# Windowed-attention row maximum: the mask addition and its constants, from score matmuls to vector reduction and shift row

A Trainium2 kernel in raw Bass, reviewed for correctness before it was run.

## The reference

~~~python
import numpy as np
import jax
import jax.numpy as jnp
def _softmax(x, axis=-1):
    return jax.nn.softmax(x, axis=axis)
def _gelu(x):
    return jax.nn.gelu(x, approximate=True)
def _silu(x):
    return jax.nn.silu(x)
def _sigmoid(x):
    return jax.nn.sigmoid(x)
def _layernorm(x, axis=-1, eps=1e-05):
    m = jnp.mean(x, axis=axis, keepdims=True)
    v = jnp.var(x, axis=axis, keepdims=True)
    return (x - m) / jnp.sqrt(v + eps)
def _scatter_add(tgt, idx, src, axis=0):
    return tgt.at[idx].add(src)
def _segment_sum(src, seg, n):
    return jax.ops.segment_sum(src, seg, n)
kernel_name = 'mk_seq_preln_d1_jaxref_r8_788ef5'
def setup_inputs(seed: int=0):
    np.random.seed(seed)
    _w = jnp.asarray
    def _L0_attn_setup():
        import jax, jax.numpy as jnp
        import numpy as np
        DIM = 256
        N_HEADS = 16
        HEAD_DIM = DIM // N_HEADS
        WINDOW = 32
        B, S = (2, 256)
        key = jax.random.key(seed)
        kx, kq, kk, kv, ko = jax.random.split(key, 5)
        bound = 1.0 / np.sqrt(DIM)
        x = jax.random.normal(kx, (B, S, DIM), dtype=jnp.float32)
        wq = jax.random.uniform(kq, (DIM, DIM), jnp.float32, -bound, bound)
        wk = jax.random.uniform(kk, (DIM, DIM), jnp.float32, -bound, bound)
        wv = jax.random.uniform(kv, (DIM, DIM), jnp.float32, -bound, bound)
        wo = jax.random.uniform(ko, (DIM, DIM), jnp.float32, -bound, bound)
        return {'x': x, 'wq': wq, 'wk': wk, 'wv': wv, 'wo': wo}
    _L0_attn_in = _L0_attn_setup()
    def _L0_ffn_setup():
        import jax, jax.numpy as jnp
        import numpy as np
        HIDDEN = 256
        INTER = 1024
        COMPRESSION = 128.9
        def _n_ctrl(out_size, in_size):
            return max(16, int(out_size * in_size / COMPRESSION))
        def _catmull_rom_grid(n_ctrl, n_samples):
            t = np.linspace(0.0, n_ctrl - 1.0, n_samples, dtype=np.float64)
            i = np.clip(np.floor(t).astype(np.int64), 0, n_ctrl - 2)
            f = (t - i).astype(np.float32)
            idx = np.stack([np.clip(i + k, 0, n_ctrl - 1) for k in (-1, 0, 1, 2)], axis=0)
            return (jnp.asarray(idx.astype(np.int32)), jnp.asarray(f))
        def spline_reconstruct(control_points, out_size, in_size):
            n = out_size * in_size
            idx, f = _catmull_rom_grid(control_points.shape[0], n)
            p0, p1, p2, p3 = (control_points[idx[0]], control_points[idx[1]], control_points[idx[2]], control_points[idx[3]])
            f2 = f * f
            f3 = f2 * f
            w = 0.5 * (2.0 * p1 + (p2 - p0) * f + (2.0 * p0 - 5.0 * p1 + 4.0 * p2 - p3) * f2 + (3.0 * p1 - p0 - 3.0 * p2 + p3) * f3)
            return w.reshape(out_size, in_size)
        key = jax.random.key(seed)
        k0, k1, k2, k3 = jax.random.split(key, 4)
        hidden_states = jax.random.normal(k0, (4, 256, HIDDEN), dtype=jnp.float32)
        gate_cp = jax.random.normal(k1, (_n_ctrl(INTER, HIDDEN),), dtype=jnp.float32) * 0.02
        up_cp = jax.random.normal(k2, (_n_ctrl(INTER, HIDDEN),), dtype=jnp.float32) * 0.02
        down_cp = jax.random.normal(k3, (_n_ctrl(HIDDEN, INTER),), dtype=jnp.float32) * 0.02
        return {'hidden_states': hidden_states, 'gate_cp': gate_cp, 'up_cp': up_cp, 'down_cp': down_cp}
    _L0_ffn_in = _L0_ffn_setup()
    _d = {'L0_attn_x': _L0_attn_in['x'], 'L0_attn_wq': _L0_attn_in['wq'], 'L0_attn_wk': _L0_attn_in['wk'], 'L0_attn_wv': _L0_attn_in['wv'], 'L0_attn_wo': _L0_attn_in['wo'], 'L0_ffn_gate_cp': _L0_ffn_in['gate_cp'], 'L0_ffn_up_cp': _L0_ffn_in['up_cp'], 'L0_ffn_down_cp': _L0_ffn_in['down_cp']}
    _x0 = _d['L0_attn_x']
    _d['L0_attn_x'] = jax.random.normal(jax.random.fold_in(jax.random.key(seed), 1), (16, 256, 256), dtype=_x0.dtype)
    del _x0
    return _d
def reference(L0_attn_x, L0_attn_wq, L0_attn_wk, L0_attn_wv, L0_attn_wo, L0_ffn_gate_cp, L0_ffn_up_cp, L0_ffn_down_cp):
    def _L0_attn_ref(x, wq, wk, wv, wo):
        import jax, jax.numpy as jnp
        import numpy as np
        DIM = 256
        N_HEADS = 16
        HEAD_DIM = DIM // N_HEADS
        WINDOW = 32
        B, S = (2, 256)
        b, s, d = x.shape
        scale = HEAD_DIM ** (-0.5)
        q = (x @ wq.T).reshape(b, s, N_HEADS, HEAD_DIM)
        k = (x @ wk.T).reshape(b, s, N_HEADS, HEAD_DIM)
        v = (x @ wv.T).reshape(b, s, N_HEADS, HEAD_DIM)
        scores = jnp.einsum('bihd,bjhd->bhij', q, k) * scale
        idx = jnp.arange(s)
        mask = idx[None, :] - idx[:, None] > WINDOW // 2
        scores = jnp.where(mask[None, None, :, :], -jnp.inf, scores)
        attn = jax.nn.softmax(scores, axis=-1)
        out = jnp.einsum('bhij,bjhd->bihd', attn, v).reshape(b, s, d)
        return out @ wo.T
    def _L0_ffn_ref(hidden_states, gate_cp, up_cp, down_cp):
        import jax, jax.numpy as jnp
        import numpy as np
        HIDDEN = 256
        INTER = 1024
        COMPRESSION = 128.9
        def _n_ctrl(out_size, in_size):
            return max(16, int(out_size * in_size / COMPRESSION))
        def _catmull_rom_grid(n_ctrl, n_samples):
            t = np.linspace(0.0, n_ctrl - 1.0, n_samples, dtype=np.float64)
            i = np.clip(np.floor(t).astype(np.int64), 0, n_ctrl - 2)
            f = (t - i).astype(np.float32)
            idx = np.stack([np.clip(i + k, 0, n_ctrl - 1) for k in (-1, 0, 1, 2)], axis=0)
            return (jnp.asarray(idx.astype(np.int32)), jnp.asarray(f))
        def spline_reconstruct(control_points, out_size, in_size):
            n = out_size * in_size
            idx, f = _catmull_rom_grid(control_points.shape[0], n)
            p0, p1, p2, p3 = (control_points[idx[0]], control_points[idx[1]], control_points[idx[2]], control_points[idx[3]])
            f2 = f * f
            f3 = f2 * f
            w = 0.5 * (2.0 * p1 + (p2 - p0) * f + (2.0 * p0 - 5.0 * p1 + 4.0 * p2 - p3) * f2 + (3.0 * p1 - p0 - 3.0 * p2 + p3) * f3)
            return w.reshape(out_size, in_size)
        gate_w = spline_reconstruct(gate_cp, INTER, HIDDEN)
        up_w = spline_reconstruct(up_cp, INTER, HIDDEN)
        down_w = spline_reconstruct(down_cp, HIDDEN, INTER)
        gate = jnp.einsum('bsh,ih->bsi', hidden_states, gate_w)
        up = jnp.einsum('bsh,ih->bsi', hidden_states, up_w)
        inter = jax.nn.silu(gate) * up
        return jnp.einsum('bsi,hi->bsh', inter, down_w)
    x = L0_attn_x
    x = x + _L0_attn_ref(_layernorm(x, axis=-1), L0_attn_wq, L0_attn_wk, L0_attn_wv, L0_attn_wo)
    x = x + _L0_ffn_ref(_layernorm(x, axis=-1), L0_ffn_gate_cp, L0_ffn_up_cp, L0_ffn_down_cp)
    return x
_drawn_inputs = setup_inputs
def setup_inputs(seed=0):
    import zlib
    import numpy as np
    out = dict(_drawn_inputs(seed))
    spreads = {}
    factors = {'L0_attn_wq': 4.059, 'L0_attn_wk': 3.93, 'L0_ffn_up_cp': 3.12, 'L0_ffn_down_cp': 3.291}
    for name, (base, spread) in spreads.items():
        noise = np.random.default_rng([zlib.crc32(name.encode()), seed]).standard_normal(out[name].shape)
        drawn = base * np.exp(spread * noise) if base else spread * noise
        out[name] = jnp.asarray(drawn.astype(out[name].dtype))
    for name, factor in factors.items():
        out[name] = (out[name] * factor).astype(out[name].dtype)
    return out
~~~

## The kernel before

This version passed the check below.

~~~python
from contextlib import ExitStack
import numpy as np
import concourse.bass as bass
from concourse import mybir
F32 = mybir.dt.float32
F32R = mybir.dt.float32r
BF16 = mybir.dt.bfloat16
ALU = mybir.AluOpType
ACT = mybir.ActivationFunctionType
AX = mybir.AxisListType
B, S, D = 16, 256, 256
H, DH = 16, 16
INTER = 1024
WINDOW = 32
AHEAD = WINDOW // 2
EPS = 1e-5
SCALE = DH ** -0.5
NEG = -1e30
SEQS = 2
T = SEQS * S
TURNS = B // SEQS
TT = T // 128
KB = D // 128
IB = INTER // 128
NP = H // 2
NG = H // 4
J1 = 128 - AHEAD
W1 = S - J1
W0 = 128 + AHEAD
SW = S + W1
STACK = 64
MROW = 3 * DH
DMA = 16
COMPRESSION = 128.9
NW = INTER * D
NC = max(16, int(NW / COMPRESSION))
NQ = NW // 128
TAPS, POWERS = 5, 4
CHUNKS = 3 * NQ // 512
def spline_grid():
    step = (NC - 1.0) / (NW - 1.0)
    first = np.clip(np.floor(np.arange(NQ) * 128 * step).astype(np.int64), 0, NC - 2)
    psi = np.arange(NQ) * 128 * step - first - 1.0
    return step, first, psi
STEP, FIRST, PSI = spline_grid()
COLUMNS = (np.arange(NQ).reshape(INTER, KB).T.reshape(-1), np.arange(NQ).reshape(D, IB).T.reshape(-1))
COLUMNS = (COLUMNS[0], COLUMNS[0], COLUMNS[1])
def spline_tables():
    p = np.arange(128) * STEP
    smooth = 0.5 * np.array([[0, 0, 2, 0, 0], [0, -1, 0, 1, 0], [-1, 4, -5, 2, 0], [-1, 3, -3, 1, 0]], np.float64)
    jump = 0.5 * np.array([[1, -2, 0, 2, -1], [1, -4, 6, -4, 1]], np.float64)
    binomial = ((1, 0, 0, 0), (1, 1, 0, 0), (1, 2, 1, 0), (1, 3, 3, 1))
    rows = np.zeros((3, 32, 2, 128), np.float64)
    for r in range(TAPS):
        for j in range(POWERS):
            for part, table in ((0, jump), (1, smooth)):
                for k in range(j, len(table)):
                    rows[:, r * POWERS + j, part] += table[k, r] * binomial[k][j] * p ** (k - j)
    rows[2] *= 0.5
    powers = np.zeros((3, 32, NQ), np.float64)
    for m in range(3):
        for j in range(POWERS):
            powers[m, j:TAPS * POWERS:POWERS] = PSI[COLUMNS[m]] ** j
    over = np.maximum(PSI[None, :] + p[:, None], 0.0) ** 2
    return (rows.reshape(96, -1).astype(np.float32), powers.reshape(96, -1).astype(np.float32),
            over.astype(np.float32))
PERIOD = 62.0
def steps_of_turn():
    out = [("x", 0, -59), ("la", 0, -55), ("la", 1, -53.5), ("lb", 0, -53), ("lb", 1, -52),
           ("zt", 0, -50), ("zt", 1, -48.5), ("ld", 0, -31), ("mt", 0, -5.5), ("ld", 1, -2.5), ("v", 0, 2),
           ("v", 1, 3.5), ("xr", 0, 8), ("xr", 1, 20), ("mt", 1, 25.5)]
    out += [("qk", i, -45 + 3 * i) for i in range(4)]
    for s in range(SEQS):
        out += [("s1", s * NP + p, 31 * s - 26 + 2.6 * p) for p in range(NP)]
        out += [("sc", s * NP + p, 31 * s + 3.9 * p) for p in range(NP)]
        out += [("ot", 2 * s, 31 * s + 34), ("ot", 2 * s + 1, 31 * s + 35.2), ("on", s, 31 * s + 38),
                ("wo", s, 31 * s + 41), ("ma", s, 31 * s + 43.5), ("mb", s, 31 * s + 45.5)]
    out += [("av", g, 7.8 * g + 8.1) for g in range(2 * NG)]
    out += [("z2", 0, 77.5), ("z2", 1, 80)]
    out += [("ga", ib, 83 + 3.7 * ib) for ib in range(IB)]
    out += [("up", ib, 84.85 + 3.7 * ib) for ib in range(IB)]
    out += [("ic", ib, 86.4 + 3.7 * ib) for ib in range(IB)]
    out += [("dn", i, 116 + 2.9 * i) for i in range(2 * TT)]
    out += [("y", 0, 128.5), ("y", 1, 140)]
    return out
def all_steps():
    out = [(t * PERIOD + at, what, t, n) for t in range(TURNS) for what, n, at in steps_of_turn()]
    out += [(-70, "raw", 0, 0), (-51, "split", 0, 0), (-47, "tap", 0, 0)]
    out += [((-33, -30.5, -28)[u] if u < 3 else -27 + 6.5 * (u - 2), "ws", 0, u) for u in range(CHUNKS)]
    return [i[1:] for i in sorted(out, key=lambda i: i[0])]
STEPS = all_steps()
def count_steps():
    seen, out = {}, {}
    for what, t, n in STEPS:
        seen[what] = seen.get(what, 0) + 1
        out[what, t, n] = seen[what]
    return out
COUNT = count_steps()
def nth(what, t, n):
    return COUNT[what, t, n] if t >= 0 else 0
RING = ("zt", "qk", "v", "mt", "av", "ot", "on", "wo", "z2", "ga", "up", "dn")
PAIRS = ("s1", "sc", "ws")
def places(kinds, banks):
    at = {i: k for k, i in enumerate(STEPS)}
    free, had, bank, before = [-1] * banks, [None] * banks, {}, {}
    for k, (what, t, n) in enumerate(STEPS):
        if what in kinds and not (what == "dn" and n % 4):
            b = min(range(banks), key=lambda i: free[i])
            assert free[b] < k, (what, t, n)
            bank[what, t, n], before[what, t, n] = b, had[b]
            had[b] = what, t, n
            free[b] = at["y", t, n // 4] if what == "dn" else k
    return bank, before
RING_BANK, RING_BEFORE = places(RING, 4)
PAIR_BANK, PAIR_BEFORE = places(PAIRS, 2)
BEFORE = {**RING_BEFORE, **PAIR_BEFORE}
def build(nc, x, wqk, wv, wo, points, powers, rows, over, ident, identb, upper, out):
    ctx = ExitStack()
    with ctx:
        def sb(name, shape, dt=F32):
            return ctx.enter_context(nc.sbuf_tensor(name, shape, dt))
        def sem(name):
            return ctx.enter_context(nc.semaphore(name))
        ID = sb("ID", [128, 128])
        IDB = sb("IDB", [128, 128], BF16)
        UP = sb("UP", [128, 256], BF16)
        WQKh = sb("WQKh", [128, KB, 2 * D], F32R)
        WQKl = sb("WQKl", [128, KB, 2 * D], F32R)
        WV = sb("WV", [128, KB, 2 * D], F32R)
        WO = sb("WO", [128, KB, 2 * D], F32R)
        WGUh = sb("WGUh", [128, 2, KB, INTER], F32R)
        WGUl = sb("WGUl", [128, 2, KB, INTER], F32R)
        WD = sb("WD", [128, IB, 2 * D], F32R)
        X = sb("X", [128, TT, D])
        X1 = [sb(f"X1{i}", [128, TT, D]) for i in range(2)]
        Z = sb("Z", [128, TT, D])
        ST, MV, VE, RSTD = ([sb(f"{n}{i}", [128, TT] + w) for i in range(2)]
                            for n, w in (("ST", [6]), ("MV", [2]), ("VE", []), ("RSTD", [])))
        HALF = sb("HALF", [128, SEQS])
        ZT = sb("ZT", [128, 2, KB, T], F32R)
        YT = sb("YT", [128, 2, KB, T], F32R)
        OTT = sb("OTT", [128, 2, KB, S], F32R)
        QM = sb("QM", [128, SEQS, NP, S], F32R)
        KS = sb("KS", [128, SEQS, NP, S], F32R)
        QKS = [sb(f"QKS{i}", [128, 2, T], F32R) for i in range(3)]
        V = sb("V", [128, TT, H, 2, DH])
        M = sb("M", [128, SEQS, 2, H])
        P = sb("P", [128, 2, 4, SW])
        OT = sb("OT", [128, NG, S])
        R = sb("R", [128, TT, H])
        MT = sb("MT", [H, S], F32R)
        STAGED = [q[:, :, :] for q in QKS] + [
            X[:, :, :].rearrange("p j d -> p (j d)").rearrange("p (a t) -> p a t", a=2).bitcast(F32R)]
        RAW = P[:, :, :, :].rearrange("p a b c -> p (a b c)")
        with ExitStack() as early:
            TAP = early.enter_context(nc.sbuf_tensor("TAP", [96, NQ], F32))
            POWER = early.enter_context(nc.sbuf_tensor("POWER", [96, NQ], F32))
            OVER = early.enter_context(nc.sbuf_tensor("OVER", [128, NQ], F32))
            W = early.enter_context(nc.sbuf_tensor("W", [128, 4, 512], F32))
            ROWS = early.enter_context(nc.sbuf_tensor("ROWS", [96, 2, 128], F32))
        IN = sb("IN", [128, IB, 2, T], F32R)
        GU = sb("GU", [128, 2, T])
        ring = [ctx.enter_context(nc.psum_tensor(f"ring{i}", [128, 512], F32)) for i in range(4)]
        pairs = [ctx.enter_context(nc.psum_tensor(f"pair{i}", [128, 2, 512], F32)) for i in range(2)]
        const_loaded, raw_loaded, points_loaded, x_loaded = map(sem, (
            "const_loaded", "raw_loaded", "points_loaded", "x_loaded"))
        qk_loaded, m_loaded = ([sem(f"{n}{s}") for s in range(SEQS)] for n in ("qk_loaded", "m_loaded"))
        xr_loaded, y_stored = ([[sem(f"{n}{i}{s}") for s in range(SEQS)] for i in range(2)]
                               for n in ("xr_loaded", "y_stored"))
        filled, raw_high, raw_low, tapped, ws_over, ws_sum, ws_high, ws_low = map(sem, (
            "filled", "raw_high", "raw_low", "tapped", "ws_over", "ws_sum", "ws_high", "ws_low"))
        zt_made, qk_made, v_made, s1_made, mt_made, sc_made, av_made, ot_made, on_made, wo_made, z2_made = map(sem, (
            "zt_made", "qk_made", "v_made", "s1_made", "mt_made", "sc_made", "av_made", "ot_made", "on_made",
            "wo_made", "z2_made"))
        ga_made, up_made, dn_made, ws_made = map(sem, ("ga_made", "up_made", "dn_made", "ws_made"))
        zt_high, qk_high, v_done, exp_done, av_done, on_high, z2_high, tanh_done, in_high = map(sem, (
            "zt_high", "qk_high", "v_done", "exp_done", "av_done", "on_high", "z2_high", "tanh_done", "in_high"))
        zt_low, qk_low, max_done, mt_done, recip_done, ot_done, on_low, wo_done, z2_low, ga_done, up_done, y_done = map(
            sem, ("zt_low", "qk_low", "max_done", "mt_done", "recip_done", "ot_done", "on_low", "wo_done", "z2_low",
                  "ga_done", "up_done", "y_done"))
        stats_done, mean_done, var_done, rstd_done, norm_done = ([sem(f"{n}{i}") for i in range(2)] for n in (
            "stats_done", "mean_done", "var_done", "rstd_done", "norm_done"))
        sel_done, in_low = map(sem, ("sel_done", "in_low"))
        N_QK, N_M = 12 * DMA, 2 * DMA
        def emptied(step):
            what, t, n = step
            if what == "dn":
                return y_done, nth("y", t, n // 4)
            done = {"zt": zt_low, "qk": qk_low, "v": v_done, "mt": mt_done, "av": av_done, "ot": ot_done, "on": on_low,
                    "wo": wo_done, "z2": z2_low, "ga": ga_done, "up": up_done, "s1": max_done, "sc": exp_done,
                    "ws": ws_sum}[what]
            return done, nth(*step)
        def bank(what, t, n):
            return ring[RING_BANK[what, t, n - n % 4 if what == "dn" else n]]
        def pair(what, t, n):
            return pairs[PAIR_BANK[what, t, n]]
        def halves(bk):
            return bk[:].rearrange("p (k t) -> p k t", k=2)
        def seq(buf, part, s):
            return buf[:, part, :, s * S:(s + 1) * S]
        def raw(i, n):
            return RAW[:, i * KB * D:(i + n) * KB * D].rearrange("p (k c) -> p k c", k=KB)
        def spline_part(u, part):
            m, j = divmod(u, 4)
            if m < 2:
                return (WGUh, WGUl)[part][:, m, j // 2, j % 2 * 512:(j % 2 + 1) * 512]
            return WD[:, 2 * j:2 * j + 2, part * D:(part + 1) * D]
        def spline_over(u):
            m, j = divmod(u, 4)
            if m < 2:
                return OVER[:].rearrange("p (o k) -> p k o", k=KB)[:, j // 2, j % 2 * 512:(j % 2 + 1) * 512]
            return OVER[:].rearrange("p (h i) -> p i h", i=IB)[:, 2 * j:2 * j + 2, :]
        def shaped(ap, u):
            return ap if u < 8 else ap.rearrange("p (a n) -> p a n", a=2)
        block = ctx.enter_context(nc.Block())
        @block.sync
        def _(sp):
            def tokens(dram, t, s, n):
                a = t * T + s * S
                return dram[a:a + n, :].rearrange("(j p) d -> p j d", p=128)
            for what, t, n in STEPS:
                if what == "raw":
                    sp.dma_start(X[:], tokens(x, 0, 0, T)).then_inc(x_loaded, DMA)
                    sp.dma_start(ID[:], ident).then_inc(const_loaded, DMA)
                    sp.dma_start(raw(0, 2), wqk.rearrange("(k p) c -> p k c", p=128)).then_inc(raw_loaded, DMA)
                    sp.dma_start(raw(2, 1), wv.rearrange("(k p) c -> p k c", p=128)).then_inc(raw_loaded, DMA)
                    sp.dma_start(raw(3, 1), wo.rearrange("(k p) c -> p k c", p=128)).then_inc(raw_loaded, DMA)
                    for dst, src in ((IDB, identb), (UP, upper)):
                        sp.dma_start(dst[:], src).then_inc(const_loaded, DMA)
                    for dst, src in ((TAP, points), (POWER, powers), (OVER, over)):
                        sp.dma_start(dst[:], src).then_inc(points_loaded, DMA)
                    sp.dma_start(ROWS[:], rows.rearrange("r (a p) -> r a p", a=2)).then_inc(points_loaded, DMA)
                elif what == "x" and t:
                    if t:
                        sp.wait_ge(zt_made, nth("zt", t - 1, 1))
                    if t:
                        sp.wait_ge(qk_loaded[0], N_QK * t)
                    if t:
                        sp.wait_ge(qk_loaded[1], N_QK * t)
                    sp.dma_start(X[:], tokens(x, t, 0, T)).then_inc(x_loaded, DMA)
                elif what == "ld":
                    sp.wait_ge(filled, 4)
                    if t:
                        sp.wait_ge(sc_made, nth("sc", t - 1, n * NP + NP - 1))
                    sp.wait_ge(qk_low, nth("qk", t, 3))
                    for i in range(4):
                        w, a = divmod(i, 2)
                        hi, lo = (STAGED[i][:, part, n * S:(n + 1) * S].bitcast(F32) for part in range(2))
                        dst, parts = ((QM, (hi, lo, hi)), (KS, (hi, hi, lo)))[w]
                        for k, src in enumerate(parts):
                            r = STACK * a + DH * k
                            sp.dma_start(dst[r:r + DH, n, :, :].bitcast(F32), src).then_inc(qk_loaded[n], DMA)
                elif what == "mt":
                    sp.wait_ge(mt_done, nth("mt", t, n))
                    for a in range(2):
                        r = STACK * a + MROW
                        sp.dma_start(QM[r:r + 1, n, :, :].bitcast(F32),
                                     MT[a * NP:(a + 1) * NP, :].bitcast(F32)).then_inc(m_loaded[n], DMA)
                elif what == "xr":
                    if t >= 2:
                        sp.wait_ge(y_stored[t % 2][n], DMA * (t // 2))
                    sp.dma_start(X1[t % 2][:, 2 * n:2 * n + 2, :], tokens(x, t, n, S)).then_inc(xr_loaded[t % 2][n], DMA)
                elif what == "y":
                    sp.wait_ge(y_done, nth("y", t, n))
                    sp.dma_start(tokens(out, t, n, S), X1[t % 2][:, 2 * n:2 * n + 2, :]).then_inc(y_stored[t % 2][n], DMA)
            for i in range(2):
                for s in range(SEQS):
                    sp.wait_ge(y_stored[i][s], DMA * TURNS // 2)
        @block.gpsimd
        def _(pool):
            nc.gpsimd.memset(HALF[:], -0.5).then_inc(filled, 1)
            pool.wait_ge(filled, 1)
            nc.gpsimd.memset(KS[32:64, :, :, :].bitcast(F32), 1.0).then_inc(filled, 1)
            pool.wait_ge(filled, 2)
            nc.gpsimd.memset(KS[96:128, :, :, :].bitcast(F32), 1.0).then_inc(filled, 1)
            pool.wait_ge(filled, 3)
            nc.gpsimd.memset(V[:, :, :, 1, :], 1.0).then_inc(filled, 1)
            pool.wait_ge(filled, 4)
            for what, t, n in STEPS:
                if what in ("la", "ma"):
                    i = 0 if what == "la" else 1
                    j = slice(2 * n, 2 * n + 2)
                    pool.wait_ge(var_done[i], nth(what, t, n))
                    nc.gpsimd.tensor_tensor(RSTD[i][:, j], VE[i][:, j], HALF[:], ALU.pow).then_inc(rstd_done[i], 1)
                elif what == "ws":
                    pool.wait_ge(ws_high, n + 1)
                    nc.gpsimd.tensor_tensor(spline_part(n, 1), shaped(W[:, n % 4, :], n), spline_part(n, 0).bitcast(F32),
                                            ALU.subtract).then_inc(ws_low, 1)
                elif what == "sc" and n % 2:
                    k = n // 2 % 2
                    pool.wait_ge(exp_done, nth("sc", t, n))
                    nc.gpsimd.affine_select(out=P[:, k, :, 0:J1], in_=P[:, k, :, 0:J1], pattern=[[0, 4], [1, J1]],
                                            compare_op=ALU.is_ge, fill=0.0, base=AHEAD,
                                            channel_multiplier=-1).then_inc(sel_done, 1)
                    nc.gpsimd.affine_select(out=P[:, k, :, S:S + 128], in_=P[:, k, :, S:S + 128],
                                            pattern=[[0, 4], [1, 128]], compare_op=ALU.is_ge, fill=0.0,
                                            base=J1 + AHEAD - 128, channel_multiplier=-1).then_inc(sel_done, 1)
                elif what == "ic":
                    pool.wait_ge(in_high, nth("ic", t, n))
                    nc.gpsimd.tensor_tensor(IN[:, n, 1, :], GU[:, n % 2, :], IN[:, n, 0, :].bitcast(F32),
                                            ALU.subtract).then_inc(in_low, 1)
        @block.scalar
        def _(act):
            copy = lambda dst, src: nc.scalar.activation(dst, src, ACT.Copy)
            for what, t, n in STEPS:
                if what == "split":
                    act.wait_ge(raw_loaded, 3 * DMA)
                    copy(WQKh[:], raw(0, 2)).then_inc(raw_high, 1)
                    copy(WV[:, :, 0:D], raw(2, 1)).then_inc(raw_high, 1)
                    copy(WO[:, :, 0:D], raw(3, 1)).then_inc(raw_high, 1)
                elif what == "ws":
                    act.wait_ge(ws_sum, n + 1)
                    copy(spline_part(n, 0), shaped(W[:, n % 4, :], n)).then_inc(ws_high, 1)
                elif what == "zt":
                    act.wait_ge(zt_made, nth("zt", t, n))
                    if t:
                        act.wait_ge(v_made, nth("v", t - 1, 1))
                    copy(seq(ZT, 0, n), halves(bank(what, t, n))).then_inc(zt_high, 1)
                elif what == "qk":
                    act.wait_ge(qk_made, nth("qk", t, n))
                    if t:
                        act.wait_ge(qk_loaded[0], N_QK * t)
                    if t:
                        act.wait_ge(qk_loaded[1], N_QK * t)
                    copy(STAGED[n][:, 0, :], bank(what, t, n)[:]).then_inc(qk_high, 1)
                elif what == "v":
                    act.wait_ge(filled, 4)
                    act.wait_ge(v_made, nth("v", t, n))
                    if t:
                        act.wait_ge(av_made, nth("av", t - 1, 2 * NG - 1))
                    for j in range(2):
                        i = copy(V[:, 2 * n + j, :, 0, :],
                                 bank(what, t, n)[:, j * D:(j + 1) * D].rearrange("p (h c) -> p h c", c=DH))
                    i.then_inc(v_done, 1)
                elif what == "sc":
                    g = n // 2
                    act.wait_ge(sc_made, nth("sc", t, n))
                    if n % 2 == 0 and (g >= 2 or t):
                        act.wait_ge(av_made, nth("av", t, g - 2) if g >= 2 else nth("av", t - 1, 2 * NG - 2 + g))
                    if t == 0 and n == 0:
                        act.wait_ge(raw_low, 3)
                    nc.scalar.activation(P[:, g % 2, 2 * (n % 2):2 * (n % 2) + 2, :], pair(what, t, n)[:, :, 0:SW],
                                         ACT.Exp, scale=SCALE).then_inc(exp_done, 1)
                elif what == "av":
                    act.wait_ge(av_made, nth("av", t, n))
                    if n == 0:
                        if t:
                            act.wait_ge(ot_made, nth("ot", t - 1, 3))
                    elif n == NG:
                        act.wait_ge(ot_made, nth("ot", t, 1))
                    copy(OT[:, n % NG, :], bank(what, t, n)[:, 0:S]).then_inc(av_done, 1)
                elif what == "on":
                    act.wait_ge(on_made, nth("on", t, n))
                    if t + n:
                        act.wait_ge(wo_made, nth("wo", t, 0) if n else nth("wo", t - 1, 1))
                    copy(OTT[:, 0, :, :], halves(bank(what, t, n))).then_inc(on_high, 1)
                elif what == "z2":
                    act.wait_ge(z2_made, nth("z2", t, n))
                    if t:
                        act.wait_ge(up_made, nth("up", t - 1, IB - 1))
                    copy(seq(YT, 0, n), halves(bank(what, t, n))).then_inc(z2_high, 1)
                elif what == "ga":
                    act.wait_ge(ga_made, nth("ga", t, n))
                    if t or n >= 2:
                        act.wait_ge(in_low, nth("ic", t, n - 2) if n >= 2 else nth("ic", t - 1, IB - 2 + n))
                    nc.scalar.activation(GU[:, n % 2, :], bank(what, t, n)[:], ACT.Tanh, scale=0.5).then_inc(tanh_done, 1)
                elif what == "ic":
                    act.wait_ge(up_done, nth("up", t, n))
                    if t:
                        act.wait_ge(dn_made, nth("dn", t - 1, 2 * TT - 1))
                    copy(IN[:, n, 0, :], GU[:, n % 2, :]).then_inc(in_high, 1)
        @block.vector
        def _(dve):
            tt = nc.vector.tensor_tensor
            ts = nc.vector.tensor_scalar
            stt = nc.vector.scalar_tensor_tensor
            def low(dst, src, high):
                return tt(dst, src, high.bitcast(F32), ALU.subtract)
            for what, t, n in STEPS:
                if what == "split":
                    dve.wait_ge(raw_high, 3)
                    low(WQKl[:], raw(0, 2), WQKh[:]).then_inc(raw_low, 1)
                    low(WV[:, :, D:2 * D], raw(2, 1), WV[:, :, 0:D]).then_inc(raw_low, 1)
                    low(WO[:, :, D:2 * D], raw(3, 1), WO[:, :, 0:D]).then_inc(raw_low, 1)
                elif what == "tap":
                    dve.wait_ge(points_loaded, 4 * DMA)
                    tt(TAP[:], TAP[:], POWER[:], ALU.mult).then_inc(tapped, 1)
                elif what == "ws":
                    dve.wait_ge(ws_made, n + 1)
                    if n >= 4:
                        dve.wait_ge(ws_low, n - 3)
                    w, pr = shaped(W[:, n % 4, :], n), pair(what, t, n)
                    tt(w, shaped(pr[:, 0, :], n), spline_over(n), ALU.mult).then_inc(ws_over, 1)
                    dve.wait_ge(ws_over, n + 1)
                    tt(w, w, shaped(pr[:, 1, :], n), ALU.add).then_inc(ws_sum, 1)
                elif what in ("la", "ma"):
                    i, src = (0, X) if what == "la" else (1, X1[t % 2])
                    if what == "la":
                        dve.wait_ge(x_loaded, DMA * (t + 1))
                    else:
                        dve.wait_ge(wo_done, nth("wo", t, n))
                    js = (2 * n, 2 * n + 1)
                    for j in js:
                        last = nc.vector.bn_stats(ST[i][:, j, :], src[:, j, :])
                    last.then_inc(stats_done[i], 1)
                    dve.wait_ge(stats_done[i], nth(what, t, n))
                    for j in js:
                        last = nc.vector.bn_aggr(MV[i][:, j, :], ST[i][:, j, :])
                    last.then_inc(mean_done[i], 1)
                    dve.wait_ge(mean_done[i], nth(what, t, n))
                    ts(VE[i][:, js[0]:js[0] + 2], MV[i][:, js[0]:js[0] + 2, 1], EPS, None, ALU.add).then_inc(var_done[i], 1)
                elif what in ("lb", "mb"):
                    i, src, dst = (0, X, X) if what == "lb" else (1, X1[t % 2], Z)
                    dve.wait_ge(rstd_done[i], nth({"lb": "la", "mb": "ma"}[what], t, n))
                    for j in (2 * n, 2 * n + 1):
                        last = ts(dst[:, j, :], src[:, j, :], MV[i][:, j, 0:1], RSTD[i][:, j:j + 1], ALU.subtract, ALU.mult)
                    last.then_inc(norm_done[i], 1)
                elif what == "zt":
                    dve.wait_ge(zt_high, nth("zt", t, n))
                    low(seq(ZT, 1, n), halves(bank(what, t, n)), seq(ZT, 0, n)).then_inc(zt_low, 1)
                elif what == "qk":
                    dve.wait_ge(qk_high, nth("qk", t, n))
                    low(STAGED[n][:, 1, :], bank(what, t, n)[:], STAGED[n][:, 0, :]).then_inc(qk_low, 1)
                elif what == "s1":
                    s, p = divmod(n, NP)
                    dve.wait_ge(s1_made, nth("s1", t, n))
                    if p == 0:
                        if t:
                            dve.wait_ge(mt_made, nth("mt", t - 1, s))
                    for it, cols in ((0, slice(0, W0)), (1, slice(W0, W0 + S))):
                        i = nc.vector.tensor_reduce(out=M[:, s, it, :].rearrange("p (a k) -> p a k", a=2)[:, :, p],
                                                    in_=pair(what, t, n)[:, :, cols], axis=AX.X, op=ALU.max, negate=True)
                    i.then_inc(max_done, 1)
                elif what == "mt":
                    dve.wait_ge(mt_made, nth("mt", t, n))
                    if t + n:
                        dve.wait_ge(m_loaded[1 - n], N_M * (t + n))
                    nc.vector.tensor_copy(MT[:], bank(what, t, n)[0:H, 0:S]).then_inc(mt_done, 1)
                elif what == "ot":
                    dve.wait_ge(ot_made, nth("ot", t, n))
                    if t:
                        dve.wait_ge(z2_made, nth("z2", t - 1, n // 2))
                    heads = bank(what, t, n)[:].rearrange("p (h c) -> p h c", c=2 * DH)
                    nc.vector.reciprocal(R[:, n, :], heads[:, :, DH]).then_inc(recip_done, 1)
                    dve.wait_ge(recip_done, nth("ot", t, n))
                    tt(Z[:, n, :].rearrange("p (h c) -> p h c", c=DH), heads[:, :, 0:DH],
                       R[:, n, :].unsqueeze(2).broadcast_to([128, H, DH]), ALU.mult).then_inc(ot_done, 1)
                elif what == "on":
                    dve.wait_ge(on_high, nth("on", t, n))
                    low(OTT[:, 1, :, :], halves(bank(what, t, n)), OTT[:, 0, :, :]).then_inc(on_low, 1)
                elif what == "wo":
                    dve.wait_ge(xr_loaded[t % 2][n], DMA * (t // 2 + 1))
                    dve.wait_ge(wo_made, nth("wo", t, n))
                    x1 = X1[t % 2][:, 2 * n:2 * n + 2, :]
                    tt(x1, x1, halves(bank(what, t, n)), ALU.add).then_inc(wo_done, 1)
                elif what == "z2":
                    dve.wait_ge(z2_high, nth("z2", t, n))
                    low(seq(YT, 1, n), halves(bank(what, t, n)), seq(YT, 0, n)).then_inc(z2_low, 1)
                elif what == "ga":
                    gu = GU[:, n % 2, :]
                    dve.wait_ge(tanh_done, nth("ga", t, n))
                    stt(out=gu, in0=gu, scalar=1.0, in1=bank(what, t, n)[:], op0=ALU.add, op1=ALU.mult).then_inc(ga_done, 1)
                elif what == "up":
                    gu = GU[:, n % 2, :]
                    dve.wait_ge(up_made, nth("up", t, n))
                    dve.wait_ge(ga_done, nth("ga", t, n))
                    tt(gu, gu, bank(what, t, n)[:], ALU.mult).then_inc(up_done, 1)
                elif what == "y":
                    dve.wait_ge(dn_made, nth("dn", t, 4 * n + 3))
                    x1 = X1[t % 2][:, 2 * n:2 * n + 2, :]
                    tt(x1, x1, halves(bank("dn", t, 4 * n)), ALU.add).then_inc(y_done, 1)
        @block.tensor
        def _(pe):
            mm = nc.tensor.matmul
            turn_to = nc.tensor.transpose
            def turn_rows(bk, src, s, done):
                for k in range(KB):
                    for it in range(2):
                        i = turn_to(bk[:, k * S + it * 128:k * S + (it + 1) * 128],
                                    src[:, 2 * s + it, k * 128:(k + 1) * 128], ID[:])
                i.then_inc(done, 1)
            def columns(b, wh, wl, act, done):
                for kb in range(KB):
                    mm(b[:], wh[:, kb], act[:, 0, kb, :], start=kb == 0, stop=False)
                    mm(b[:], wh[:, kb], act[:, 1, kb, :], start=False, stop=False)
                    i = mm(b[:], wl[:, kb], act[:, 0, kb, :], start=False, stop=kb == KB - 1)
                i.then_inc(done, 1)
            def rows_of(b, first, blocks, act, w):
                for k in blocks:
                    mm(b, act(k, 0), w[:, k, 0:D], start=first and k == 0, stop=False, skip_group_check=True)
                    mm(b, act(k, 0), w[:, k, D:2 * D], start=False, stop=False, skip_group_check=True)
                    i = mm(b, act(k, 1), w[:, k, 0:D], start=False, stop=False, skip_group_check=True)
                return i
            for what, t, n in STEPS:
                if BEFORE.get((what, t, n)):
                    pe.wait_ge(*emptied(BEFORE[what, t, n]))
                if what in RING:
                    bk = bank(what, t, n)
                if what == "raw":
                    pe.wait_ge(const_loaded, 3 * DMA)
                elif what == "ws":
                    pe.wait_ge(tapped, 1)
                    m, j = divmod(n, 4)
                    for part in range(2):
                        i = mm(pair(what, t, n)[:, part, :], ROWS[32 * m:32 * m + 32, part, :],
                               TAP[32 * m:32 * m + 32, j * 512:(j + 1) * 512], start=True, stop=True)
                    i.then_inc(ws_made, 1)
                elif what == "zt":
                    pe.wait_ge(norm_done[0], nth("lb", t, n))
                    turn_rows(bk, X, n, zt_made)
                elif what == "qk":
                    pe.wait_ge(raw_low, 3)
                    pe.wait_ge(zt_low, nth("zt", t, 1))
                    cols = slice(n * 128, (n + 1) * 128)
                    columns(bk, WQKh[:, :, cols], WQKl[:, :, cols], ZT, qk_made)
                elif what == "v":
                    pe.wait_ge(zt_low, nth("zt", t, 1))
                    for j in range(2):
                        i = rows_of(bk[:, j * D:(j + 1) * D], j == 0, range(KB),
                                    lambda k, part: ZT[:, part, k, (2 * n + j) * 128:(2 * n + j + 1) * 128], WV)
                    i.then_inc(v_made, 1)
                elif what == "s1":
                    s, p = divmod(n, NP)
                    if p == 0:
                        pe.wait_ge(qk_loaded[s], N_QK * (t + 1))
                    pr = pair(what, t, n)
                    for it, c, w in ((0, 0, W0), (1, W0, S)):
                        for a in range(2):
                            r = slice(STACK * a, STACK * a + MROW)
                            mm(pr[:, a, c:c + w], QM[r, s, p, it * 128:(it + 1) * 128], KS[r, s, p, 0:w],
                               start=it == 0, stop=False, skip_group_check=True)
                    for a in range(2):
                        i = mm(pr[:, a, AHEAD:AHEAD + 384].rearrange("p (i j) -> p i j", j=128)[:, 0:3:2, :],
                               IDB[:], UP[:].rearrange("p (i j) -> p i j", i=2), start=False, stop=True,
                               skip_group_check=True)
                    i.then_inc(s1_made, 1)
                elif what == "mt":
                    pe.wait_ge(max_done, nth("s1", t, n * NP + NP - 1))
                    for it in range(2):
                        i = turn_to(bk[0:H, it * 128:(it + 1) * 128], M[:, n, it, :], ID[:])
                    i.then_inc(mt_made, 1)
                elif what == "sc":
                    s, p = divmod(n, NP)
                    if p == 0:
                        pe.wait_ge(m_loaded[s], N_M * (t + 1))
                    pr = pair(what, t, n)
                    for jt, c, w in ((0, 0, S), (1, S, W1)):
                        for a in range(2):
                            r = slice(STACK * a, STACK * a + MROW + 1)
                            i = mm(pr[:, a, c:c + w], KS[r, s, p, jt * 128:(jt + 1) * 128], QM[r, s, p, S - w:S],
                                   start=jt == 0, stop=jt == 1, skip_group_check=True)
                    i.then_inc(sc_made, 1)
                elif what == "av":
                    pe.wait_ge(v_done, nth("v", t, 1))
                    pe.wait_ge(sel_done, nth("sc", t, 2 * n + 1) // 2 * 2)
                    for jt, c, w in ((0, 0, S), (1, S, W1)):
                        for hl in range(4):
                            i = mm(bk[32 * hl:32 * hl + 32, S - w:S],
                                   V[:, n // NG * 2 + jt, n % NG * 4 + hl, :, :].rearrange("p a c -> p (a c)"),
                                   P[:, n % 2, hl, c:c + w], start=jt == 0, stop=jt == 1)
                    i.then_inc(av_made, 1)
                elif what == "ot":
                    pe.wait_ge(av_done, nth("av", t, n // 2 * NG + NG - 1))
                    for g in range(NG):
                        i = turn_to(bk[:, g * 128:(g + 1) * 128], OT[:, g, n % 2 * 128:(n % 2 + 1) * 128], ID[:])
                    i.then_inc(ot_made, 1)
                elif what == "on":
                    pe.wait_ge(ot_done, nth("ot", t, 2 * n + 1))
                    turn_rows(bk, Z, n, on_made)
                elif what == "wo":
                    pe.wait_ge(on_low, nth("on", t, n))
                    for j in range(2):
                        i = rows_of(bk[:, j * D:(j + 1) * D], j == 0, range(KB),
                                    lambda k, part: OTT[:, part, k, j * 128:(j + 1) * 128], WO)
                    i.then_inc(wo_made, 1)
                elif what == "z2":
                    pe.wait_ge(norm_done[1], nth("mb", t, n))
                    turn_rows(bk, Z, n, z2_made)
                elif what in ("ga", "up"):
                    pe.wait_ge(ws_low, 8)
                    pe.wait_ge(z2_low, nth("z2", t, 1))
                    inner = slice(n * 128, (n + 1) * 128)
                    m = ("ga", "up").index(what)
                    columns(bk, WGUh[:, m, :, inner], WGUl[:, m, :, inner], YT, (ga_made, up_made)[m])
                elif what == "dn":
                    pe.wait_ge(ws_low, CHUNKS)
                    pe.wait_ge(in_low, nth("ic", t, IB - 1))
                    j, part = divmod(n, 2)
                    i = rows_of(bk[:, j % 2 * D:(j % 2 + 1) * D], j % 2 == 0,
                                range(part * IB // 2, (part + 1) * IB // 2),
                                lambda k, hl: IN[:, k, hl, j * 128:(j + 1) * 128], WD)
                    i.then_inc(dn_made, 1)
def kernel(L0_attn_x, L0_attn_wq, L0_attn_wk, L0_attn_wv, L0_attn_wo, L0_ffn_gate_cp, L0_ffn_up_cp,
           L0_ffn_down_cp):
    import ml_dtypes
    import concourse.bacc as bacc
    from concourse.bass_utils import run_bass_kernel_spmd
    def windows(cp, columns):
        cp = np.asarray(cp)
        at = np.clip(FIRST[columns][None, :] + np.arange(-1, TAPS - 1)[:, None], 0, NC - 1)
        rows = np.zeros((32, NQ), np.float32)
        rows[:TAPS * POWERS] = np.repeat(cp[at], POWERS, axis=0)
        return rows
    def by_head(w):
        return np.asarray(w).reshape(NP, 2, DH, D).transpose(3, 1, 2, 0).reshape(D, D)
    rows, powers, over = spline_tables()
    upper = np.triu(np.ones((128, 128)), 1) * NEG
    arrays = {
        "x": np.asarray(L0_attn_x).reshape(B * S, D),
        "wqk": np.concatenate([by_head(L0_attn_wq), by_head(L0_attn_wk)], axis=1),
        "wv": np.asarray(L0_attn_wv).T,
        "wo": np.asarray(L0_attn_wo).T,
        "points": np.concatenate([windows(c, q) for c, q in zip((L0_ffn_gate_cp, L0_ffn_up_cp, L0_ffn_down_cp), COLUMNS)]),
        "powers": powers,
        "rows": rows,
        "over": over,
        "ident": np.eye(128, dtype=np.float32),
        "identb": np.eye(128, dtype=ml_dtypes.bfloat16),
        "upper": np.concatenate([upper, np.zeros((128, AHEAD)), upper[:, :J1]], axis=1).astype(ml_dtypes.bfloat16),
    }
    arrays = {k: np.ascontiguousarray(v) for k, v in arrays.items()}
    nc = bacc.Bacc("TRN2", target_bir_lowering=False, num_devices=1)
    args = [nc.dram_tensor(k, v.shape, mybir.dt.from_np(v.dtype), kind="ExternalInput").ap()
            for k, v in arrays.items()]
    out = nc.dram_tensor("out", (B * S, D), F32, kind="ExternalOutput").ap()
    build(nc, *args, out)
    r = run_bass_kernel_spmd(nc, [arrays], core_ids=[0])
    return r.results[0]["out"].reshape(B, S, D)
~~~

## The change

The first score pass no longer adds the window mask with an identity matmul on the tensor engine. The vector engine adds a bf16 mask and takes the row maximum in one fused `tensor_tensor_reduce` per head and query block, straight from PSUM. The maximum is now stored with its own sign, so the constant shift row of `KS` becomes -1.0 and the second pass still computes score minus maximum. The two mask constants are replaced by one `MASK` tile laid out like the score columns.

~~~diff
--- before.py
+++ after.py
@@ -15,8 +15,9 @@
 AHEAD = WINDOW // 2
 EPS = 1e-5
 SCALE = DH ** -0.5
 NEG = -1e30
+LOWEST = -3e38
 SEQS = 2
 T = SEQS * S
 TURNS = B // SEQS
 TT = T // 128
@@ -113,18 +114,17 @@
     return bank, before
 RING_BANK, RING_BEFORE = places(RING, 4)
 PAIR_BANK, PAIR_BEFORE = places(PAIRS, 2)
 BEFORE = {**RING_BEFORE, **PAIR_BEFORE}
-def build(nc, x, wqk, wv, wo, points, powers, rows, over, ident, identb, upper, out):
+def build(nc, x, wqk, wv, wo, points, powers, rows, over, ident, masks, out):
     ctx = ExitStack()
     with ctx:
         def sb(name, shape, dt=F32):
             return ctx.enter_context(nc.sbuf_tensor(name, shape, dt))
         def sem(name):
             return ctx.enter_context(nc.semaphore(name))
         ID = sb("ID", [128, 128])
-        IDB = sb("IDB", [128, 128], BF16)
-        UP = sb("UP", [128, 256], BF16)
+        MASK = sb("MASK", [128, W0 + S], BF16)
         WQKh = sb("WQKh", [128, KB, 2 * D], F32R)
         WQKl = sb("WQKl", [128, KB, 2 * D], F32R)
         WV = sb("WV", [128, KB, 2 * D], F32R)
         WO = sb("WO", [128, KB, 2 * D], F32R)
@@ -224,10 +224,9 @@
                     sp.dma_start(ID[:], ident).then_inc(const_loaded, DMA)
                     sp.dma_start(raw(0, 2), wqk.rearrange("(k p) c -> p k c", p=128)).then_inc(raw_loaded, DMA)
                     sp.dma_start(raw(2, 1), wv.rearrange("(k p) c -> p k c", p=128)).then_inc(raw_loaded, DMA)
                     sp.dma_start(raw(3, 1), wo.rearrange("(k p) c -> p k c", p=128)).then_inc(raw_loaded, DMA)
-                    for dst, src in ((IDB, identb), (UP, upper)):
-                        sp.dma_start(dst[:], src).then_inc(const_loaded, DMA)
+                    sp.dma_start(MASK[:], masks).then_inc(const_loaded, DMA)
                     for dst, src in ((TAP, points), (POWER, powers), (OVER, over)):
                         sp.dma_start(dst[:], src).then_inc(points_loaded, DMA)
                     sp.dma_start(ROWS[:], rows.rearrange("r (a p) -> r a p", a=2)).then_inc(points_loaded, DMA)
                 elif what == "x" and t:
@@ -269,11 +268,11 @@
         @block.gpsimd
         def _(pool):
             nc.gpsimd.memset(HALF[:], -0.5).then_inc(filled, 1)
             pool.wait_ge(filled, 1)
-            nc.gpsimd.memset(KS[32:64, :, :, :].bitcast(F32), 1.0).then_inc(filled, 1)
+            nc.gpsimd.memset(KS[32:64, :, :, :].bitcast(F32), -1.0).then_inc(filled, 1)
             pool.wait_ge(filled, 2)
-            nc.gpsimd.memset(KS[96:128, :, :, :].bitcast(F32), 1.0).then_inc(filled, 1)
+            nc.gpsimd.memset(KS[96:128, :, :, :].bitcast(F32), -1.0).then_inc(filled, 1)
             pool.wait_ge(filled, 3)
             nc.gpsimd.memset(V[:, :, :, 1, :], 1.0).then_inc(filled, 1)
             pool.wait_ge(filled, 4)
             for what, t, n in STEPS:
@@ -426,11 +425,16 @@
                     dve.wait_ge(s1_made, nth("s1", t, n))
                     if p == 0:
                         if t:
                             dve.wait_ge(mt_made, nth("mt", t - 1, s))
-                    for it, cols in ((0, slice(0, W0)), (1, slice(W0, W0 + S))):
-                        i = nc.vector.tensor_reduce(out=M[:, s, it, :].rearrange("p (a k) -> p a k", a=2)[:, :, p],
-                                                    in_=pair(what, t, n)[:, :, cols], axis=AX.X, op=ALU.max, negate=True)
+                    if n == 0 and t == 0:
+                        dve.wait_ge(const_loaded, 2 * DMA)
+                    for it, c, w in ((0, 0, W0), (1, W0, S)):
+                        for a in range(2):
+                            scores = pair(what, t, n)[:, a, c:c + w]
+                            i = nc.vector.tensor_tensor_reduce(
+                                out=scores, in0=scores, in1=MASK[:, c:c + w], scale=1.0,
+                                scalar=LOWEST, op0=ALU.add, op1=ALU.max, accum_out=M[:, s, it, a * NP + p:a * NP + p + 1])
                     i.then_inc(max_done, 1)
                 elif what == "mt":
                     dve.wait_ge(mt_made, nth("mt", t, n))
                     if t + n:
@@ -496,9 +500,9 @@
                     pe.wait_ge(*emptied(BEFORE[what, t, n]))
                 if what in RING:
                     bk = bank(what, t, n)
                 if what == "raw":
-                    pe.wait_ge(const_loaded, 3 * DMA)
+                    pe.wait_ge(const_loaded, 2 * DMA)
                 elif what == "ws":
                     pe.wait_ge(tapped, 1)
                     m, j = divmod(n, 4)
                     for part in range(2):
@@ -526,14 +530,10 @@
                     pr = pair(what, t, n)
                     for it, c, w in ((0, 0, W0), (1, W0, S)):
                         for a in range(2):
                             r = slice(STACK * a, STACK * a + MROW)
-                            mm(pr[:, a, c:c + w], QM[r, s, p, it * 128:(it + 1) * 128], KS[r, s, p, 0:w],
-                               start=it == 0, stop=False, skip_group_check=True)
-                    for a in range(2):
-                        i = mm(pr[:, a, AHEAD:AHEAD + 384].rearrange("p (i j) -> p i j", j=128)[:, 0:3:2, :],
-                               IDB[:], UP[:].rearrange("p (i j) -> p i j", i=2), start=False, stop=True,
-                               skip_group_check=True)
+                            i = mm(pr[:, a, c:c + w], QM[r, s, p, it * 128:(it + 1) * 128], KS[r, s, p, 0:w],
+                                   start=it == 0, stop=it == 1, skip_group_check=True)
                     i.then_inc(s1_made, 1)
                 elif what == "mt":
                     pe.wait_ge(max_done, nth("s1", t, n * NP + NP - 1))
                     for it in range(2):
@@ -614,10 +614,10 @@
         "powers": powers,
         "rows": rows,
         "over": over,
         "ident": np.eye(128, dtype=np.float32),
-        "identb": np.eye(128, dtype=ml_dtypes.bfloat16),
-        "upper": np.concatenate([upper, np.zeros((128, AHEAD)), upper[:, :J1]], axis=1).astype(ml_dtypes.bfloat16),
+        "masks": np.concatenate([np.zeros((128, AHEAD)), upper, np.zeros((128, 128 + AHEAD)), upper[:, :J1]],
+                                axis=1).astype(ml_dtypes.bfloat16),
     }
     arrays = {k: np.ascontiguousarray(v) for k, v in arrays.items()}
     nc = bacc.Bacc("TRN2", target_bir_lowering=False, num_devices=1)
     args = [nc.dram_tensor(k, v.shape, mybir.dt.from_np(v.dtype), kind="ExternalInput").ap()
~~~

## The check

The check is the build for the chip, then a run in the instruction-level simulator with its race detector on. The run must end, and the outputs must be finite and agree with the reference within bounds. The ways it can end:

A. it passes
B. a data race: two accesses to the same memory (SBUF, PSUM or DRAM) that nothing orders, a PSUM bank conflict among them
C. a semaphore race: a wait that different increments can meet, or an increment or clear that is not ordered with a wait and can change what the wait sees
D. deadlock or hang: instructions wait on each other for ever, whether the build finds the cycle, the simulator stops, or the run times out
E. NaN or inf turns up in an output or on the way
F. wrong values: finite, but they differ from the reference by more than the check allows
G. a read of memory that was never written or still holds another tile's data, or an access out of bounds
H. the build refuses the kernel: no space, an operand or instruction that the hardware rules do not allow, or a check of the builder such as low-precision accumulation
I. the chip stops the program with an error

## The review, before the run

**Mask layout.** `MASK` is `[128, W0 + S]`, which is 144 + 256 = 400 columns.
- The host array has 16 zeros, 128 columns of `upper`, 144 zeros and 112 columns of `upper`, also 400.
- Block 0: column 16+j is masked when j > row, so key - query > 16.
- Block 1 starts at column 144. Column 288+j is key 144+j for query 128+row, masked when j > row. This matches the reference and the old matmul placement (columns 16–143 and 272–399).

**Sign.** `negate=True` is gone, so `M` holds +max. `KS[32:64]` and `KS[96:128]` are filled with -1.0. The `ld` DMAs overwrite rows 0–47 and 64–111 only, so rows 48 and 112 keep -1.0. The `sc` matmul uses `MROW + 1` rows and adds -1.0 · max. `s1` stops at `MROW`, so the shift row stays out of the first pass.

**Index of the maximum.** The old write went to `(a k)` at `[:, :, p]`, which is a*8+p. The new `M[:, s, it, a * NP + p:...]` is the same place, so the `mt` rows `MT[a * NP:(a + 1) * NP]` still match.

**PSUM groups.** For each bank `a`, the `it == 0` matmul starts and clears the bank's bits. The `it == 1` matmul then finds columns 144–399 clear and overwrites them. Every column in 0–399 is written before it is read. Start on the first and stop on the second is the pattern `sc` already uses, with the same `skip_group_check=True`.

**New PSUM writes by the vector engine.** `out=scores` writes back in place, fp32, over exactly the bytes read. The next occupant of the pair waits in the tensor queue on `emptied`, which for `s1` is `max_done`. That increment sits on the fourth and last reduction, so it covers the writes as well as the reads. Vector writes do not change the written-bits, and every later group in these banks begins with a start matmul. Nobody reads the masked scores afterwards.

**Ordering of M.** The `mt_made` wait at `p == 0` still protects `M[:, s]` from being overwritten before the previous turn's transpose. The transpose waits for the last `max_done` of its sequence.

**Semaphores.** `const_loaded` now receives two DMAs, 32 in all. The tensor wait fell from 3 to `2 * DMA`. The vector engine waits for 32 before its first read of `MASK`. Both waits need the full total, so no partial count can meet them. The loads are issued in the wait-free `raw` step, so no cycle arises. `s1_made` still rises once per step, on the final matmul.

**Space.** Two tiles of 256 + 512 bytes become one of 800, so 32 bytes more per partition. The listed tiles sum to about 212,584 bytes at the `IN`/`GU` peak, against 212,992 usable. That is tight, but small-tile padding to 32 bytes adds only about 88.

**Operand rules.** Only `in0` is in PSUM. `in1` is bf16 in SBUF, and both start at partition 0. The PSUM output is 4-byte, as the Trainium skill's "PSUM — Partial Sum Buffer" page requires. `accum_out` is fp32 `[128, 1]`.

**Numerics.** Adding zero is exact for unmasked scores, -1e30 loses to every real score, and the seed -3e38 is finite and below both. `scale=1.0` is neutral. The probabilities are still masked later by `affine_select`.

**Arguments.** `build` takes `ident, masks, out`, in the same order as the `arrays` dictionary. No use of `IDB` or `UP` remains.

**Least trusted place.** The `tensor_tensor_reduce` call is the one instruction form not used before in this kernel: mixed fp32 and bf16 inputs, PSUM output in place, add followed by max, with a seed. A builder restriction there, or an unexpected meaning of `scalar`, would be the likeliest failure. Nothing in the code shows one.

A 76%, B 3%, C 1%, D 2%, E 2%, F 5%, G 1%, H 9%, I 1%

Forecast: A

## The result

The version passed the check. It also gave the right result on a Trainium2 chip.

## An earlier try

An earlier version of this change was refused by the build:

~~~text
AssertionError: ran out of SBUF while allocating tensor GU (dt.float32[128, 2, 512]); need 4096B, have 3744B (base=225600, top=229344)
  line 626, in kernel: build(nc, *args, out)
  line 163, in build: GU = sb("GU", [128, 2, T])
  line 122, in sb: return ctx.enter_context(nc.sbuf_tensor(name, shape, dt))
~~~

From that version to this one:

~~~diff
--- before.py
+++ after.py
@@ -124,7 +124,6 @@
             return ctx.enter_context(nc.semaphore(name))
         ID = sb("ID", [128, 128])
         MASK = sb("MASK", [128, W0 + S], BF16)
-        MASKED = sb("MASKED", [128, S], BF16)
         WQKh = sb("WQKh", [128, KB, 2 * D], F32R)
         WQKl = sb("WQKl", [128, KB, 2 * D], F32R)
         WV = sb("WV", [128, KB, 2 * D], F32R)
@@ -431,8 +430,9 @@
                         dve.wait_ge(const_loaded, 2 * DMA)
                     for it, c, w in ((0, 0, W0), (1, W0, S)):
                         for a in range(2):
+                            scores = pair(what, t, n)[:, a, c:c + w]
                             i = nc.vector.tensor_tensor_reduce(
-                                out=MASKED[:, 0:w], in0=pair(what, t, n)[:, a, c:c + w], in1=MASK[:, c:c + w], scale=1.0,
+                                out=scores, in0=scores, in1=MASK[:, c:c + w], scale=1.0,
                                 scalar=LOWEST, op0=ALU.add, op1=ALU.max, accum_out=M[:, s, it, a * NP + p:a * NP + p + 1])
                     i.then_inc(max_done, 1)
                 elif what == "mt":
~~~

## Which parts matter

Each of these was run through the same check:

- the change without its part at lines 273 to 432 (from `nc.gpsimd.memset(KS[32:64, :, :, :].bitcast(F32), 1.0).then_inc(filled`) of the kernel before: passed the check

## Why

**Space is the one place shown to be fragile.** The earlier try held an extra `MASKED = sb("MASKED", [128, S], BF16)`, which is 512 bytes per partition. The build stopped at `GU`: "need 4096B, have 3744B (base=225600, top=229344)". The shortage was 352 bytes. Dropping `MASKED` moves the base to 225,088, so `GU` ends at 229,184 and 160 bytes remain. Writing the masked scores back with `out=scores` is therefore what lets the kernel build, since the product needs no SBUF tile.

**The write-back in PSUM.** Each of the four reductions reads and rewrites its own columns of one head's bank. `i.then_inc(max_done, 1)` sits on the fourth. The next user of that pair passes `pe.wait_ge(*emptied(BEFORE[what, t, n]))`, and for an `s1` occupant that semaphore is `max_done`. So the tensor engine starts there only after all four write-backs. An increment on the first reduction would have freed the banks with three still to run (not run). In each bank the next group begins with a `start=` matmul, which clears the written-bits, so that group's matmuls overwrite whatever the vector engine left in their columns.

**The group without the mask matmul.** The first matmul of each bank has `start=it == 0`, the second `stop=it == 1`, and together they write columns 0 to 399. The reductions read exactly these.

**The shift.** `M` now holds the maximum with its own sign, and rows 48 and 112 of `KS` hold -1.0. The `ld` DMAs write rows 0 to 47 and 64 to 111, so these rows survive. Sign and constant must change together. With only one changed, the second pass would add the maximum. Softmax cancels any shift common to a row, so this would show only through overflow, underflow or lost precision (not run).

**The constants.** `const_loaded` receives two DMAs, 32 in all, and both waits ask for `2 * DMA`. Had the tensor engine kept `3 * DMA`, its wait at `raw` would ask for 48 and never be met (not run). That wait precedes all its work, so by `s1_made` the mask has already landed. The vector engine's own wait states the order directly.

**What the left-out run decides.** With the part at lines 273 to 432 left out, the fill is 1.0 and the maximum is the old negated `tensor_reduce`. The mask matmul is still gone, so that maximum runs over unmasked scores. It passed. A maximum that includes forbidden keys is only a shift as large or larger. `affine_select` still zeroes the forbidden probabilities, and the row sum from the ones in `V` divides the shift out. On these inputs the first-pass mask is not needed for a right answer.

**What stays unsettled.** For the same reason, the pass hardly tests the columns of `MASK` or the exact role of `scalar=LOWEST` and `scale=1.0`. A moderately wrong maximum would likely pass too. The mask layout rests on counting: 16 zeros, 128 columns, 144 zeros, 112 columns, 400 in all. The runs do show that the build accepts the fused instruction with fp32 PSUM in place and bf16 from SBUF, and that it yields a usable shift. No timing is shown.

## On a chip

The result states that this version was also right on a Trainium2 chip, so the fused instruction's in-place PSUM form is not left to the simulator alone. The Trainium skill's "PSUM — Partial Sum Buffer" page says two PSUM tensor inputs to one vector instruction would read the second as zeros with no error. By the code, of the two tensor inputs only `in0` is in PSUM, and since the shift cancels, the chip's right answer does not prove every row maximum exact either.

## The review in hindsight

The forecast was right. The deciding steps were the release of the pair, "That increment sits on the fourth and last reduction, so it covers the writes as well as the reads", and the joint check of the sign of `M` with the -1.0 rows.

The space paragraph has a real flaw. It called the fit tight but set about 212,584 bytes against 212,992 and added about 88 for padding, which leaves some 320. The allocator's own figures from the earlier try put the margin at 160 bytes, with a top of 229,344. The sum of the tiles is right; the limit and the remaining overhead were estimates. The conclusion held, but a further tile of 320 bytes would have looked possible and been refused.

The review also wrote "The probabilities are still masked later by `affine_select`" without drawing the consequence. The first-pass mask then affects only the shift, so a mask that lets forbidden keys through need not fail this check, as the left-out run shows; one that hides allowed keys could make the maximum too small and was not run. That lowers the risk of letter F and also lowers what a pass can prove.

Naming the fused reduction as the least trusted place was fair, because it was the only new instruction form. The build accepted it.

## What to carry to other kernels

When a new instruction needs somewhere to put an unwanted elementwise result, count the free bytes first: here one 512-byte tile broke the build and writing back in place fixed it. If the result goes back into PSUM, check that the semaphore freeing the bank is raised by the last write, not only by the last read. A softmax row shift cancels, so where the probabilities are masked separately, as here, a passing output says little about the mask or the maximum behind the shift; check the mask's columns by counting, and change a stored sign together with the constant that multiplies it.
